# A change to a kernel

A Trainium2 kernel in raw Bass. Each change is traced through the code before it is run; then its result is given, and at the end why.

## The inputs

From the reference program:

~~~python
kernel_name = 'mk_lm_tower_d1_tok_ids768_r4_17db94'
~~~

The reference program's inputs, by name, type and shape:

~~~text
x: int32 [16, 512]
L0_tok_wte: float32 [50257, 192]
L0_tok_W_proj: float32 [512, 192]
L0_tok_ln_w: float32 [192]
L0_tok_ln_b: float32 [192]
L0_tok_W_val: float32 [512, 192]
L0_tok_W_out: float32 [192, 512]
L0_tok_trace0: float32 [8, 64, 64]
L0_attn_w_qkv: float32 [192, 576]
L0_attn_w_out: float32 [192, 192]
L0_ffn_w_fc: float32 [768, 192]
L0_ffn_b_fc: float32 [768]
L0_ffn_w_proj: float32 [192, 768]
L0_ffn_b_proj: float32 [192]
L0_ffn_alpha_e: float32 [3]
L0_ffn_alpha_r: float32 [3]
~~~

## The kernel

This version passes the check below. Parts that the changes do not touch are left out, as marked.

~~~python
from contextlib import ExitStack
import numpy as np
import concourse.bass as bass
from concourse import mybir
F32 = mybir.dt.float32
BF16 = mybir.dt.bfloat16
F32R = mybir.dt.float32r
I32 = mybir.dt.int32
ACT = mybir.ActivationFunctionType
ALU = mybir.AluOpType
AX_X = mybir.AxisListType.X
P = 128
B, S, D = 16, 512, 192
C = D // 2
CH = 8
TS = S // CH
LAG = 2
NG = TS // 4
NR = NG // 2
TH, TD = 8, 64
NH, HD = 12, 16
NT = S // P
HID, HC = 768, 6
EPS = 1e-5
DECAY = 0.99
UPDATE = 0.1 / (B * (S - LAG))
SCALE = float(D) ** -0.5
EMBED = [96, 144, 192]
RATIO = [2, 3, 4]
QPARTS = [0, 0, 1, 0, 1, 2]
KPARTS = [0, 1, 0, 2, 1, 0]
ST = 6 * HD
MAXIMA = NH * NT
STEPS = 24
LATE_MAX_AT = 0
H0_AT = (1, 2)
KEYS_AT = (3, 4)
NORM_AT = (5, 6)
PROJECT_AT = (8, 10, 11, 12)
LAST_SUMS_AT = 9
SUMS_AT = (13, 21)
HEADS_AT = (14, 15)
OUT_AT = (16, 19)
EARLY_MAX_AT = 17
VALUES_AT = (6, 10, 14, 18, 22)
LAST_VALUES_AT = 1
MAX_AT = [(int(s != KEYS_AT[0]), int(s in VALUES_AT + (LAST_VALUES_AT,)), int(s in VALUES_AT + (LAST_VALUES_AT,)),
           int(s in H0_AT + PROJECT_AT + OUT_AT), int(s in PROJECT_AT + (SUMS_AT[1] - 2,))) for s in range(STEPS)]
assert sum(sum(counts) for counts in MAX_AT) == MAXIMA
MAX_ALONE = [(0, 0, 0, 2, 2) if s in PROJECT_AT else (0, 0, 0, 0, 16 * (abs(s - EARLY_MAX_AT) == 1))
             for s in range(STEPS)]
LOTS = [(0, 8), (8, NH)]
# ... lines 53 to 55 left out
MIX_STEPS = 17 + 9 + 1
RSQRT_SEED = 0x5F3759DF
NEWTON = 3
RSQRT_STEPS = 1 + 3 * NEWTON
def wait(eng, sem, value):
    if not (isinstance(value, int) and value <= 0):
        eng.wait_ge(sem, value)
def wait_apart(eng, sem, value, passed):
    wait(eng, sem, value)
    if not isinstance(value, int):
        eng.sem_inc(passed, 1)
def tower(nc, ids, wte, wpT, wvT, wpN, woT, t0T, lnw, lnb, wqk, wout, w0T, bfc, w1T, bproj,
          al_e, al_r, out):
    lnx_d = nc.dram_tensor("lnx_d", [B, C, 2, S], F32).ap()
    parts_d = nc.dram_tensor("parts_d", [3, 4 * C, S], BF16).ap()
    h0_d = nc.dram_tensor("h0_d", [B, P, NT * D], F32).ap()
    y_d = nc.dram_tensor("y_d", [B, P, NT * D], F32).ap()
    with ExitStack() as top:
        places = {}
        def sb(name, shape, dt, ctx=top):
            places[name] = -(-nc.sbuf_base // 32) * 32
            return ctx.enter_context(nc.sbuf_tensor(name, shape, dt))
        def sem(name):
            return top.enter_context(nc.semaphore(name))
        ps = top.enter_context(nc.psum_tensor("ps", [P, 8, 512], F32))
        ident = sb("ident", [P, P], F32)
        M = sb("M", [C, 2, D], F32)
# ... lines 83 to 117 left out
        def step(dve, ins):
            chain[0] += 1
            ins.then_inc(v_mix, 1)
            dve.wait_ge(v_mix, chain[0])
        def mix_rooms(dve):
            for room in (c0[:, :, :], c1[:, :, :], c0b[:, :], c1b[:, :]):
                step(dve, dve.memset(room, 0.0))
        def mix_start(dve):
            dve.wait_ge(d_al, 32)
            for i in range(3):
                step(dve, dve.tensor_scalar(a[:, 3 * i:3 * i + 3], ar[:, :], ae[:, i:i + 1], None, ALU.mult))
            dve.wait_ge(g_mask, 12)
            step(dve, dve.tensor_scalar(ema[:, :], a[0:C, :], em[:, 0:1], None, ALU.mult))
            for ij in range(9):
                step(dve, dve.tensor_scalar(hma[:, ij, :], hm[:, ij, :], a[:, ij:ij + 1], None, ALU.mult))
        def mix(dve, ij):
            i, j = ij // 3, ij % 3
            e, h = EMBED[i], RATIO[j] * EMBED[i]
            dve.tensor_scalar(c0[:, 0, 0:h], c0[:, 0, 0:h], a[0:C, ij:ij + 1], None, ALU.add)
            if i:
                upper = a[0:C, ij:ij + 1] if i == 2 else ema[:, ij:ij + 1]
                dve.tensor_scalar(c0[:, 1, 0:h], c0[:, 1, 0:h], upper, None, ALU.add)
            for k in range((h + P - 1) // P):
                dve.tensor_scalar(c1[:, k, 0:e], c1[:, k, 0:e], hma[:, ij, k:k + 1], None, ALU.add)
            dve.tensor_tensor(c0b[:, :], c0b[:, :], hma[:, ij, :], ALU.add)
            step(dve, dve.tensor_scalar(c1b[:, 0:e], c1b[:, 0:e], a[:, ij:ij + 1], None, ALU.add))
        def mix_end(dve):
            dve.wait_ge(d_ffn, 16 * 4)
            dve.tensor_tensor(w0[:, :, :], w0[:, :, :], c0[:, :, :], ALU.mult)
            dve.tensor_tensor(w1[:, :, :], w1[:, :, :], c1[:, :, :], ALU.mult)
            dve.tensor_tensor(b0[:, :], b0[:, :], c0b[:, :], ALU.mult)
            step(dve, dve.tensor_tensor(b1[:, :], b1[:, :], c1b[:, :], ALU.mult))
        with ExitStack() as ph:
            tok = sb("tok", [P, TS + LAG, D], F32, ph)
            xn = sb("xn", [P, 2, 4, D + 2], F32, ph)
            idx = sb("idx", [P, TS], I32, ph)
            keeps = sb("keeps", [P, B], F32, ph)
            keep = sb("keep", [P, 1], F32, ph)
            st = sb("st", [P, 8, 6], F32, ph)
            mv = [sb(f"mv{k}", [P, 8, 2], F32, ph) for k in range(2)]
            ve = [sb(f"ve{k}", [P, 8], F32, ph) for k in range(2)]
            rstd = [sb(f"rstd{k}", [P, 8], F32, ph) for k in range(2)]
            newt = sb("newt", [P, 8], F32, ph)
            zero = sb("zero", [P, D], F32, ph)
            wqk_s = sb("wqk_s", [C, 2, 2 * D], F32, ph)
            wp = sb("wp", [C + 1, 2, TH * TD], F32, ph)
            wv = sb("wv", [C, 2, TH * TD], F32, ph)
            wpn = sb("wpn", [2 * TD, TH // 2, D], F32, ph)
            wo = sb("wo", [TD, TH, D], F32, ph)
            t0 = sb("t0", [TD, TH, TD], F32, ph)
            lw = sb("lw", [C, 2], F32, ph)
            lb = sb("lb", [C, 2], F32, ph)
            bcol = sb("bcol", [C, 2, C + 1], F32, ph)
            G = sb("G", [C + 1, 2, D], F32, ph)
            U = sb("U", [C, 2, TH * TD], F32, ph)
            trace = sb("trace", [TD, TH, TD], F32, ph)
            X = sb("X", [2 * TD, TH // 2, D], F32, ph)
            gath = [sem(f"gath{k}") for k in range(4)]
# ... lines 176 to 188 left out
            v_wp = sem("v_wp")
            t_m = sem("t_m")
            c_m = sem("c_m")
            lnx = wide[0:C, :].rearrange("p (c n) -> p c n", c=2)
            tr = [[ps[0:C, 2 * k + c, :].rearrange("p (t q) -> p t q", t=4) for c in range(2)] for k in range(2)]
            G_ps = [ps[0:C, 4, 0:D], ps[0:C + 1, 5, 0:D]]
            trace_ps = ps[0:TD, 6, :].rearrange("p (h q) -> p h q", h=TH)
            X_ps = ps[:, 0:TH // 2, 0:D]
            M_ps = ps[0:C, 4:6, 0:D]
            def tile_of(t):
                return tok[:, bass.ds(t, 1), :].rearrange("p o f -> p (o f)")
            block = ph.enter_context(nc.Block())
            @block.sync
            def _(sp):
                sp.dma_start(idx[:, :], ids).then_inc(d_idx, 16)
                for to, of in ((lw[:, :], lnw), (lb[:, :], lnb), (wp[0:C, :, :], wpT), (wv[:, :, :], wvT),
                               (wpn[:, :, :], wpN), (wo[:, :, :], woT), (t0[:, :, :], t0T), (wqk_s[:, :, :], wqk),
                               (wout_s[:, :, :], wout)):
                    sp.dma_start(to, of).then_inc(d_const, 16)
                for to, of in ((w0[:, :, :], w0T), (w1[:, :, :], w1T), (b0[:, :], bfc),
                               (b1[:, :], bproj.to_broadcast([P, D]))):
                    sp.dma_start(to, of).then_inc(d_ffn, 16)
                sp.dma_start(ae[:, :], al_e.to_broadcast([P, 3])).then_inc(d_al, 16)
                sp.dma_start(ar[:, :], al_r.to_broadcast([P, 3])).then_inc(d_al, 16)
                sp.wait_ge(gath[0], 64)
                sp.dma_start(tok[0:P - 1, TS:TS + LAG, :], tok[1:P, 0:LAG, :]).then_inc(d_tail, 16)
                sp.dma_start(tok[P - 1:P, TS:TS + LAG, :], tok[0:1, 0:LAG, :]).then_inc(d_tail, 16)
                sp.wait_ge(a_ln, 2 * NG)
                sp.dma_start(lnxb[:, :, 1:S], lnx[:, :, 0:S - 1]).then_inc(d_x, 16)
                for b in range(B // 2):
                    sp.dma_start(lnx_d[b, :, :, :], lnx[:, :, b * S:(b + 1) * S]).then_inc(d_lnx[b // 4], 16)
            @block.gpsimd
            def _(pool):
                pool.memset(ident[:, :], 0.0).then_inc(g_const, 1)
                pool.memset(keeps[:, :], 1.0).then_inc(g_const, 1)
                pool.memset(half[:, :], -0.5).then_inc(g_const, 1)
                pool.memset(lnxb[:, :, 0:1], 0.0).then_inc(g_const, 1)
                pool.wait_ge(g_const, 4)
                pool.affine_select(out=ident[:, :], in_=ident[:, :], compare_op=ALU.not_equal, fill=1.0,
                                   base=0, pattern=[[-1, P]], channel_multiplier=1).then_inc(g_const, 1)
                pool.affine_select(out=keeps[:, :], in_=keeps[:, :], compare_op=ALU.not_equal, fill=0.0,
                                   base=-(CH - 1), pattern=[[-CH, B]], channel_multiplier=1).then_inc(g_const, 1)
                pool.wait_ge(d_idx, 16)
                for t in range(TS):
                    if t % 4 == 0:
                        wait(pool, gath[t // 4 % 4], 64 * (t // 16))
                    pool.indirect_dma_start(out=tok[:, t, :], out_offset=None, in_=wte,
                                            in_offset=bass.IndirectOffsetOnAxis(ap=idx[:, t:t + 1], axis=0)
                                            ).then_inc(gath[t // 4 % 4], 16)
                pool.memset(hm[:, :, :], 1.0).then_inc(g_mask, 1)
                pool.wait_ge(g_mask, 1)
                pool.memset(em[:, :], 1.0).then_inc(g_mask, 1)
                pool.wait_ge(g_mask, 2)
                pool.affine_select(out=em[:, :], in_=em[:, :], compare_op=ALU.is_ge, fill=0.0,
                                   base=EMBED[1] - C - 1, pattern=[[0, 1]], channel_multiplier=-1).then_inc(g_mask, 1)
                for ij in range(9):
                    pool.wait_ge(g_mask, 3 + ij)
                    pool.affine_select(out=hm[:, ij, :], in_=hm[:, ij, :], compare_op=ALU.is_ge, fill=0.0,
                                       base=RATIO[ij % 3] * EMBED[ij // 3] - 1, pattern=[[-P, HC]],
                                       channel_multiplier=-1).then_inc(g_mask, 1)
                pool.wait_ge(a_ln, 2 * NG)
                for b in range(B // 2, B):
                    pool.dma_start(lnx_d[b, :, :, :], lnx[:, :, b * S:(b + 1) * S]).then_inc(d_lnx[b // 4], 16)
            @block.scalar
            def _(act):
                act.wait_ge(d_const, 16 * 9)
                with act.Fori(0, NG // 2) as it:
                    for k in range(2):
                        g = 2 * it + k
                        act.wait_ge(t_tr, g + 1)
                        for c in range(2):
                            view = lnx[:, c, :].rearrange("p (q t) -> p t q", t=TS)
                            act.activation(view[:, bass.ds(4 * g, 4), :], tr[k][c], ACT.Identity,
                                           scale=lw[:, c:c + 1], bias=lb[:, c:c + 1]).then_inc(a_ln, 1)
                act.wait_ge(t_m, 1)
                for i in range(2):
                    act.copy(G[0:C + i, i, :], G_ps[i]).then_inc(c_m, 1)
                act.wait_ge(t_m, 2)
                for i in range(2):
                    act.copy(U[:, i, :], ps[0:C, i, :]).then_inc(c_m, 1)
                act.wait_ge(t_m, 4)
                act.copy(X[:, :, :], X_ps).then_inc(c_m, 1)
                act.wait_ge(t_m, 5)
                act.copy(M[:, :, :], M_ps).then_inc(c_m, 1)
            @block.vector
            def _(dve):
                dve.memset(xn[:, :, :, D:D + 1], 1.0).then_inc(v_ch, 1)
                dve.memset(zero[:, :], 0.0).then_inc(v_ch, 1)
                dve.memset(bcol[:, :, :], 0.0).then_inc(v_ch, 1)
                mix_rooms(dve)
                dve.wait_ge(v_ch, 3)
                dve.wait_ge(d_const, 16 * 9)
                dve.tensor_copy(bcol[:, :, C:C + 1], lb[:, :].rearrange("p (c o) -> p c o", o=1)).then_inc(v_bcol, 1)
                dve.wait_ge(t_bw, 1)
                for c in range(2):
                    dve.tensor_scalar(wp[0:C, c, :], wp[0:C, c, :], lw[:, c:c + 1], None, ALU.mult).then_inc(v_wp, 1)
                dve.tensor_copy(wp[C:C + 1, 1, :], ps[C:C + 1, 6, :]).then_inc(v_wp, 1)
# ... lines 286 to 290 left out
                def statistics(r, k, it, i):
                    wait(dve, gath[2 * k + i], 64 * (it + 1))
                    for j in range(4):
                        dve.bn_stats(st[:, 4 * i + j, :], tile_of(8 * r + 4 * i + j)).then_inc(v_st, 1)
                def variances(r, k):
                    wait_apart(dve, v_st, 8 * r + 8, passed)
                    wait_apart(dve, v_xn, 8 * (r - 1), passed)
                    for j in range(8):
                        dve.bn_aggr(mv[k][:, j, :], st[:, j, :]).then_inc(v_ag, 1)
                    dve.wait_ge(v_ag, 8 * r + 8)
                    dve.tensor_scalar(ve[k][:, :], mv[k][:, :, 1], EPS, None, ALU.add).then_inc(v_var, 1)
# ... lines 302 to 323 left out
                def pair(r, k, k_next, it_next):
                    statistics(r + 1, k_next, it_next, 0)
                    normalise(r, k)
                    statistics(r + 1, k_next, it_next, 1)
                    variances(r + 1, k_next)
                    deviations(r + 1, k_next)
# ... lines 330 to 343 left out
                dve.tensor_scalar(tok[:, TS:TS + LAG, :], tok[:, TS:TS + LAG, :], keep[:, 0:1], None,
                                  ALU.mult).then_inc(v_ag, 4)
                normalise(NR - 1, 1)
                mix_start(dve)
                for ij in range(4):
                    mix(dve, ij)
                dve.wait_ge(t_m, 3)
                dve.scalar_tensor_tensor(out=trace[:, :, :], in0=trace_ps, scalar=UPDATE, in1=t0[:, :, :],
                                         op0=ALU.mult, op1=ALU.add).then_inc(c_m, 1)
                for ij in range(4, 9):
                    mix(dve, ij)
            @block.tensor
            def _(pe):
                pe.wait_ge(v_bcol, 1)
                for c in range(2):
                    last = pe.matmul(ps[0:C + 1, 6, :], bcol[:, c, :], wp[0:C, c, :], start=(c == 0), stop=(c == 1))
                last.then_inc(t_bw, 1)
                pe.matmul(G_ps[0], zero[:, 0:C], zero[:, :], start=True, stop=False).then_inc(t_G, 1)
                pe.matmul(G_ps[1], zero[:, 0:C + 1], zero[:, :], start=True, stop=False).then_inc(t_G, 1)
                pe.wait_ge(g_const, 5)
                def group(g, k):
                    pe.wait_ge(v_xn, 4 * g + 4)
                    wait(pe, a_ln, 2 * (g - 1))
                    for c in range(2):
                        for j in range(4):
                            last = pe.transpose(tr[k][c][:, j, :], xn[:, k, j, c * C:(c + 1) * C], ident[:, :])
                    last.then_inc(t_tr, 1)
                    pe.wait_ge(v_ag, 4 * (g + 2))
                    for j in range(4):
                        later = tile_of(4 * g + j + LAG)
                        pe.matmul(G_ps[0], xn[:, k, j, 0:C], later, start=False, stop=False)
                        last = pe.matmul(G_ps[1], xn[:, k, j, C:D + 1], later, start=False, stop=False)
                    last.then_inc(t_G, 1)
                group(0, 0)
                group(1, 1)
                with pe.Fori(1, NG // 2) as it:
                    group(2 * it, 0)
                    group(2 * it + 1, 1)
                pe.matmul(G_ps[0], zero[:, 0:C], zero[:, :], start=False, stop=True)
                pe.matmul(G_ps[1], zero[:, 0:C + 1], zero[:, :], start=False, stop=True).then_inc(t_m, 1)
                pe.wait_ge(c_m, 2)
                pe.wait_ge(v_wp, 4)
                pe.wait_ge(a_ln, 2 * NG)
                for i in range(2):
                    for c in range(2):
                        last = pe.matmul(ps[0:C, i, :], G[0:C + c, c, i * C:(i + 1) * C], wp[0:C + c, c, :],
                                         start=(c == 0), stop=(c == 1))
                last.then_inc(t_m, 1)
                pe.wait_ge(c_m, 4)
                for h in range(TH):
                    for c in range(2):
                        last = pe.matmul(trace_ps[:, h, :], wv[:, c, h * TD:(h + 1) * TD],
                                         U[:, c, h * TD:(h + 1) * TD], start=(c == 0), stop=(c == 1))
                last.then_inc(t_m, 1)
                pe.wait_ge(c_m, 5)
                for h in range(TH):
                    last = pe.matmul(X_ps[TD * (h % 2):TD * (h % 2 + 1), h // 2, :], trace[:, h, :], wo[:, h, :],
                                     start=True, stop=True)
                last.then_inc(t_m, 1)
                pe.wait_ge(c_m, 6)
                for i in range(2):
                    for h in range(TH // 2):
                        last = pe.matmul(M_ps[:, i, :], wpn[:, h, i * C:(i + 1) * C], X[:, h, :],
                                         start=(h == 0), stop=(h == TH // 2 - 1))
                last.then_inc(t_m, 1)
        h0 = sb("h0", [P, NT, D], F32)
        z = y = sb("z_or_y", [P, NT, D], F32)
# ... lines 411 to 429 left out
        E = wide[:, 0:16 * S].rearrange("p (u j i n) -> p u j i n", u=2, j=4, i=2)
# ... lines 431 to 433 left out
        ROWS = ST + 2
# ... lines 435 to 452 left out
        t_qk, a_exp = sem("t_qk"), sem("a_exp")
        t_pv = sem("t_pv")
        a_o, t_to = sem("a_o"), sem("t_to")
        v_rc, v_nm = sem("v_rc"), sem("v_nm")
# ... lines 457 to 459 left out
        def tiles(room, k):
            return room[:, k * NT * D:(k + 1) * NT * D].rearrange("p (t e) -> p t e", t=NT)
# ... lines 462 to 467 left out
        def over(name, shape, dt, at):
            return nc.alloc_sbuf_tensor_at(name, shape, dt, offset=at)
# ... lines 470 to 492 left out
        def load_sums(sp, n, k):
            wait(sp, f_h, n - 1)
            for to, of in ((hin[k], h0_d), (yin[k], y_d)):
                sp.dma_start(to.rearrange("p t e -> p (t e)"),
                             of[bass.ds(n, 1), :, :].rearrange("o p m -> (o p) m")).then_inc(f_ld[k], 16)
# ... lines 498 to 510 left out
        def ffn_deviations(pool, n):
            pool.wait_ge(f_var, n + 1)
            pool.tensor_tensor(rstd3[:, :], ve3[:, :], half[:, 0:NT], ALU.pow).then_inc(f_rstd, 1)
        def ffn_normalise(dve, n, k):
            dve.wait_ge(f_rstd, n + 1)
            wait(dve, f_zt, 2 * n)
            for t in range(NT):
                dve.tensor_scalar(fz[:, t, :], hs[k][:, t, :], mv3[:, t, 0:1], rstd3[:, t:t + 1],
                                  ALU.subtract, ALU.mult).then_inc(f_z, 1)
        def ffn_transpose(pe, n, c):
            width = (P, D - P)[c]
            if c == 0:
                pe.wait_ge(f_z, NT * n + NT)
                wait(pe, f_zl, 3 * n)
            for t in range(NT):
                last = pe.transpose(ps[0:width, 4 + c, t * P:(t + 1) * P], fz[:, t, c * P:c * P + width], ident[:, :])
            last.then_inc(f_zt, 1)
        def ffn_high(act, n, k, c):
            width = (P, D - P)[c]
            act.wait_ge(f_zt, 2 * n + c + 1)
            if c == 0:
                wait(act, f_up, HC * (n - 1))
            act.copy(zc[k][0:width, c, :], ps[0:width, 4 + c, :]).then_inc(f_zh, 1)
        def ffn_low(dve, n, k):
            half_p = P // 2
            dve.wait_ge(f_zh, 2 * n + 2)
            for to, (at, c) in zip(((half_p, 1), (0, 2), (half_p, 2)), ((0, 0), (half_p, 0), (0, 1))):
                dve.tensor_tensor(zc[k][to[0]:to[0] + half_p, to[1], :], ps[at:at + half_p, 4 + c, :],
                                  zc[k][at:at + half_p, c, :].bitcast(F32), ALU.subtract).then_inc(f_zl, 1)
        attention = ExitStack()
        block = attention.enter_context(nc.Block())
        @block.sync
        def _(sp):
            def load_x(n):
                wait_apart(sp, t_h0, 2 * n, passed)
                sp.dma_start(lnxb[:, :, 1:S], lnx_d[bass.ds(n, 1), :, :, 0:S - 1].rearrange("o p c t -> (o p) c t")
                             ).then_inc(d_x, 16)
            def store_h0(n):
                wait_apart(sp, a_h0, 2 * n + 2, passed)
                sp.dma_start(h0_d[bass.ds(n, 1), :, :].rearrange("o p m -> (o p) m"),
                             h0[:, :, :].rearrange("p t e -> p (t e)")).then_inc(d_h0, 16)
            def store_part(n, r):
                for g in range(3):
                    wait_apart(sp, d_st[g], 192 * n, passed)
                sp.wait_ge((a_hi, v_mid, p_lo)[r], (4, 2, 2)[r] * (n + 1))
                sp.dma_start(parts_d[r, :, :].rearrange("(c p) t -> p c t", p=C),
                             part[r][:, :, :]).then_inc(d_pt[r], 16)
# ... lines 558 to 566 left out
            def load_max(n, par, lot):
                lo, hi = LOTS[lot]
                sp.wait_ge(v_m, 2 * n + lot + 1)
                wait(sp, t_qk, STEPS * (n - 1))
                for r in range(2):
                    sp.dma_start(qs[par][ST + r:ST + r + 1, lo:hi, :], mrow[lot][:, r, :]).then_inc(d_m[lot], 16)
            def store_y(n):
                wait_apart(sp, a_y, 2 * n + 2, passed)
                sp.dma_start(y_d[bass.ds(n, 1), :, :].rearrange("o p m -> (o p) m"),
                             y[:, :, :].rearrange("p t e -> p (t e)")).then_inc(d_y, 16)
            def sequence(b, par, ahead=True, first=False, front=True, last=False):
                load_max(b, par, 1)
                if front:
                    store_h0(b + 2)
                if ahead:
                    load_x(b + 3)
                if front:
                    store_part(b + 2, 0)
                    load_stacks(b + 2, par, 0, 0)
                if not last:
                    load_max(b + 1, 1 - par, 0)
                if front:
                    for r in (1, 2):
                        store_part(b + 2, r)
                    for r in (1, 2):
                        load_stacks(b + 2, par, 0, r)
                if not first:
                    store_y(b - 1)
                if front:
                    for g in (1, 2):
                        for r in range(3):
                            load_stacks(b + 2, par, g, r)
# ... lines 599 to 626 left out
            sp.wait_ge(d_h0, 16)
            sp.wait_ge(d_y, 16)
            load_sums(sp, 0, 0)
            sp.wait_ge(p_w0c, 1)
            for to, at, of, frm, n in W0_PIECES:
                part_w = (w0_hi, w0_lo)[to // 3]
                sp.dma_start(w0c[at:at + n, to, :].bitcast(F32), part_w[frm:frm + n, of, :].bitcast(F32)).then_inc(d_w0c, 16)
            sequence(B - 1, 1, ahead=False, front=False, last=True)
            store_y(B - 1)
            sp.wait_ge(d_h0, 16 * B)
            sp.wait_ge(d_y, 16 * B)
        @block.gpsimd
        def _(pool):
            def norm(n):
                for i in range(2):
                    pool.wait_ge(v_v2, 2 * n + i + 1)
                    pool.tensor_tensor(rstd2[:, 2 * i:2 * i + 2], ve2[:, 2 * i:2 * i + 2], half[:, 0:2],
                                       ALU.pow).then_inc(p_r2, 1)
            def split(n):
                for w in range(2):
                    pool.wait_ge(a_hi, 4 * n + 2 * w + 2)
                    wait(pool, v_mid, 2 * n)
                    pool.tensor_tensor(rest[:, 2 * w:2 * w + 2, :], x[:, 2 * w:2 * w + 2, :],
                                       part[0][:, 2 * w:2 * w + 2, :], ALU.subtract).then_inc(p_rest, 1)
                for w in range(2):
                    pool.wait_ge(v_mid, 2 * n + w + 1)
                    wait(pool, d_pt[2], 16 * n)
                    pool.tensor_tensor(part[2][:, 2 * w:2 * w + 2, :], rest[:, 2 * w:2 * w + 2, :],
                                       part[1][:, 2 * w:2 * w + 2, :], ALU.subtract).then_inc(p_lo, 1)
            pool.memset(ks[0][ST:ROWS, :, :], 1.0).then_inc(g_ones, 1)
            for k in range(2):
                pool.wait_ge(g_ones, 1 + k)
                pool.memset(kaug[k][:, :, :, HD:2 * HD], 1.0).then_inc(g_ones, 1)
            pool.wait_ge(g_ones, 3)
            for n in range(2):
                norm(n)
                split(n)
            for k in range(4):
                pool.wait_ge(d_lnx[k], 64)
            pool.wait_ge(p_lo, 4)
            pool.memset(ks[1][ST:ROWS, :, :], 1.0).then_inc(g_ones, 1)
            pool.wait_ge(g_ones, 4)
            pool.wait_ge(v_mix, MIX_STEPS)
            pool.tensor_copy(w0_hi[:, :, :], w0[:, :, :]).then_inc(p_w0, 1)
            pool.wait_ge(p_w0, 1)
            pool.tensor_tensor(w0_lo[:, :, :], w0[:, :, :], w0_hi[:, :, :].bitcast(F32),
                               ALU.subtract).then_inc(p_w0, 1)
            norm(2)
            split(2)
            with pool.Fori(3, B) as n:
                norm(n)
                split(n)
            pool.wait_ge(t_qk, STEPS * (B - 1))
            pool.memset(w0c[P // 2:P, 4, :].bitcast(F32), 0.0).then_inc(p_w0c, 1)
            pool.wait_ge(p_w0c, 1)
            pool.tensor_copy(w1c[:, :, 0, :], w1[:, :, :]).then_inc(p_w1c, 1)
            pool.wait_ge(p_w1c, 1)
            pool.tensor_tensor(w1c[:, :, 1, :], w1[:, :, :], w1c[:, :, 0, :].bitcast(F32),
                               ALU.subtract).then_inc(p_w1c, 1)
            ffn_deviations(pool, 0)
        @block.scalar
        def _(act):
            def h0_copy(n, i, bank=7):
                act.wait_ge(t_h0, 2 * n + i + 1)
                if i == 0:
                    wait(act, v_z, NT * n)
                    wait(act, d_h0, 16 * n)
                act.copy(h0[:, 2 * i:2 * i + 2, :],
                         ps[:, bank, 0:2 * D].rearrange("p (t e) -> p t e", t=2)).then_inc(a_h0, 1)
            def zh_copy(n, c, bank=7):
                act.wait_ge(t_zt, 2 * n + c + 1)
                wait(act, t_pr, 4 * n)
                act.copy(zT_hi[:, c, :], ps[0:C, bank, :]).then_inc(a_zh, 1)
# ... lines 700 to 708 left out
            def k_copy(n, par, c):
                act.wait_ge(t_kt, 2 * n + c + 1)
                wait(act, t_pv, 6 * (n - 1))
                act.copy(kaug[par][:, :, 6 * c:6 * c + 6, 0:HD],
                         mb[:, 0:NT * C].rearrange("p (t h d) -> p t h d", t=NT, h=6)).then_inc(a_kt, 1)
            def y_copy(n, i):
                act.wait_ge(t_op, 2 * n + i + 1)
                wait(act, d_y, 16 * n)
                act.copy(y[:, 2 * i:2 * i + 2, :],
                         mb[:, 0:2 * D].rearrange("p (t e) -> p t e", t=2)).then_inc(a_y, 1)
            def exp(b, s):
                u = s // 4
                act.wait_ge(t_qk, STEPS * b + s + 1)
                if s % 4 == 0:
                    wait(act, t_pv, 6 * b + u - 1)
                act.activation(E[:, u % 2, s % 4, :, :], ps[:, 2 * (s % 2):2 * (s % 2) + 2, :], ACT.Exp,
                               scale=SCALE).then_inc(a_exp, 1)
            def o_copy(n, g):
                act.wait_ge(t_pv, 6 * n + 2 * g + 2)
                wait(act, t_to, 3 * n + g)
                act.copy(o[:, :], ps[:, 6, :]).then_inc(a_o, 1)
            def aT_copy(n, c):
                act.wait_ge(t_at, 2 * n + c + 1)
                wait(act, t_op, 2 * n)
                act.copy(aT[:, c, :], mb[0:C, :]).then_inc(a_at, 1)
            def sequence(b, par, main=True, first=False, front=True, last=False):
                for s in range(STEPS):
                    if main:
                        exp(b, s)
                        if s in (VALUES_AT[1], VALUES_AT[3]):
                            o_copy(b, s // 8 - 1)
                    if s == LAST_VALUES_AT and not first:
                        o_copy(b - 1, 2)
                    if s in H0_AT and front:
                        h0_copy(b + 2, H0_AT.index(s))
                    if s in KEYS_AT and not last:
                        k_copy(b + 1, 1 - par, KEYS_AT.index(s))
                    if s in NORM_AT and front:
                        zh_copy(b + 2, NORM_AT.index(s))
                    if s in PROJECT_AT and front:
                        x_copy(b + 2, PROJECT_AT.index(s))
                    if s in HEADS_AT and not first:
                        aT_copy(b - 1, HEADS_AT.index(s))
                    if s in OUT_AT and not first:
                        y_copy(b - 1, OUT_AT.index(s))
# ... lines 754 to 768 left out
            sequence(B - 3, 1)
            sequence(B - 2, 0, front=False)
            sequence(B - 1, 1, front=False, last=True)
            o_copy(B - 1, 2)
            for c in range(2):
                aT_copy(B - 1, c)
            for i in range(2):
                y_copy(B - 1, i)
            act.wait_ge(t_pr, 4 * B)
            for c in range(2):
                ffn_high(act, 0, 0, c)
        @block.vector
        def _(dve):
            def norm(n, i):
                dve.wait_ge(a_h0, 2 * n + i + 1)
                for t in (2 * i, 2 * i + 1):
                    dve.bn_stats(st2[:, t, :], h0[:, t, :]).then_inc(v_s2, 1)
                wait_apart(dve, v_s2, NT * n + 2 * i + 2, passed)
                for t in (2 * i, 2 * i + 1):
                    dve.bn_aggr(mv2[:, t, :], st2[:, t, :]).then_inc(v_a2, 1)
                dve.wait_ge(v_a2, NT * n + 2 * i + 2)
                dve.tensor_scalar(ve2[:, 2 * i:2 * i + 2], mv2[:, 2 * i:2 * i + 2, 1], EPS, None,
                                  ALU.add).then_inc(v_v2, 1)
            def normalise(n, i):
# ... lines 793 to 799 left out
            def z_low(n, c, bank=7):
                dve.wait_ge(a_zh, 2 * n + c + 1)
                dve.tensor_tensor(zT_lo[:, c, :], ps[0:C, bank, :], zT_hi[:, c, :].bitcast(F32),
                                  ALU.subtract).then_inc(v_zl, 1)
            def middle(n, w):
                dve.wait_ge(p_rest, 2 * n + w + 1)
                wait(dve, d_pt[1], 16 * n)
                dve.tensor_copy(part[1][:, 2 * w:2 * w + 2, :], rest[:, 2 * w:2 * w + 2, :]).then_inc(v_mid, 1)
            def maxima(n, k):
                dve.wait_ge(t_mx, MAXIMA * n + k + 1)
                if k % (8 * NT) == 0:
                    wait(dve, t_mt, 2 * n - 1 + k // (8 * NT))
                dve.tensor_reduce(mx[:, k % NT, k // NT:k // NT + 1], ps[:, 4 + k % 2, :], AX_X,
                                  ALU.max).then_inc(v_mx, 1)
# ... lines 814 to 821 left out
            def weigh(n, par, g):
                heads = mb[:, :].rearrange("p (t h c) -> p t h c", t=NT, h=4)
                dve.wait_ge(t_to, 3 * n + g + 1)
                dve.reciprocal(recip[:, :, :, :], heads[:, :, :, HD:HD + 1]).then_inc(v_rc, 1)
                dve.wait_ge(v_rc, 3 * n + g + 1)
                wait(dve, t_at, 2 * (n - 1))
                dve.tensor_tensor(at[par][:, :, 64 * g:64 * (g + 1)].rearrange("p t (h d) -> p t h d", h=4),
                                  heads[:, :, :, 0:HD], recip[:, :, :, :].to_broadcast([P, NT, 4, HD]),
                                  ALU.mult).then_inc(v_nm, 1)
            def sequence(b, par, main=True, first=False, front=True, last=False):
                k = 0
                for s in range(STEPS):
                    counts = (MAX_AT if main else MAX_ALONE)[s]
                    for place in range(5):
                        if place == 3 and s == H0_AT[1] and front:
                            norm(b + 2, 0)
                        if place == 4:
                            if s == LATE_MAX_AT and main:
                                max_rows(b, 1)
                            if s == H0_AT[1] + 1 and front:
                                norm(b + 2, 1)
                                if not main:
                                    mix_end(dve)
                                normalise(b + 2, 0)
                                normalise(b + 2, 1)
                            if s in NORM_AT and front:
                                z_low(b + 2, NORM_AT.index(s))
                            if s == LAST_SUMS_AT and not first:
                                weigh(b - 1, 1 - par, 2)
                            if s in (PROJECT_AT[1] + 2, PROJECT_AT[3] + 3) and front:
                                middle(b + 2, (s - PROJECT_AT[1]) // 3)
                            if s in SUMS_AT and main:
                                weigh(b, par, SUMS_AT.index(s))
                            if s == EARLY_MAX_AT and not last:
                                max_rows(b + 1, 0)
                        if not last:
                            for _ in range(counts[place]):
                                maxima(b + 1, k)
                                k += 1
# ... lines 861 to 872 left out
                sequence(2 * it, 0)
                sequence(2 * it + 1, 1)
            sequence(B - 4, 0)
            sequence(B - 3, 1)
            sequence(B - 2, 0, front=False)
            sequence(B - 1, 1, front=False, last=True)
            dve.wait_ge(t_kt, 2 * B)
            ffn_variances(dve, 0, 0)
            ffn_normalise(dve, 0, 0)
            weigh(B - 1, 1, 2)
            ffn_low(dve, 0, 0)
        @block.tensor
        def _(pe):
            def h0_tiles(n, i, t, bank=7):
                if i == 0 and t == 0:
                    pe.wait_ge(d_x, 16 * n + 16)
                for c in range(2):
                    last = pe.matmul(ps[:, bank, t * D:(t + 1) * D],
                                     lnxb[:, c, (2 * i + t) * P:(2 * i + t + 1) * P], M[:, c, :],
                                     start=(c == 0), stop=(c == 1))
                if t == 1:
                    last.then_inc(t_h0, 1)
            def z_transpose(n, c, bank=7):
                pe.wait_ge(v_z, NT * n + NT)
                for t in range(NT):
                    last = pe.transpose(ps[0:C, bank, t * P:(t + 1) * P], z[:, t, c * C:(c + 1) * C], ident[:, :])
                last.then_inc(t_zt, 1)
# ... lines 900 to 907 left out
            def k_transpose(n, c):
                pe.wait_ge(a_x, 4 * n + 4)
                for t in range(NT):
                    last = pe.transpose(mb[:, t * C:(t + 1) * C], x[:, 2 + c, t * P:(t + 1) * P], ident[0:C, 0:C])
                last.then_inc(t_kt, 1)
            def max_scores(n, par, k):
                h, t = k // NT, k % NT
                if k % (4 * NT) == 0:
                    pe.wait_ge(d_st[h // 4], 192 * n + 192)
                wait(pe, v_mx, MAXIMA * n + k - 1)
                pe.matmul(ps[:, 4 + k % 2, :], qs[par][0:ST, h, t * P:(t + 1) * P], ks[par][0:ST, h, :],
                          start=True, stop=True).then_inc(t_mx, 1)
            def max_transpose(n, lot):
                lo, hi = LOTS[lot]
                pe.wait_ge(v_mx, MAXIMA * n + NT * hi)
                for t in range(NT):
                    last = pe.transpose(mb[0:hi - lo, t * P:(t + 1) * P], mx[:, t, lo:hi], ident[:, :])
                last.then_inc(t_mt, 1)
# ... lines 926 to 935 left out
            def values(b, par, u, i):
# ... lines 937 to 946 left out
                if i == 1:
                    last.then_inc(t_pv, 1)
            def o_transpose(n, g):
                pe.wait_ge(a_o, 3 * n + g + 1)
                for t in range(NT):
                    last = pe.transpose(mb[:, t * P:(t + 1) * P], o[:, t * P:(t + 1) * P], ident[:, :])
                last.then_inc(t_to, 1)
            def a_transpose(n, par, c):
                pe.wait_ge(v_nm, 3 * n + 3)
                for t in range(NT):
                    last = pe.transpose(mb[0:C, t * P:(t + 1) * P], at[par][:, t, c * C:(c + 1) * C], ident[:, :])
                last.then_inc(t_at, 1)
            def out_tiles(n, i, t):
                if t == 0:
                    pe.wait_ge(a_at, 2 * n + 2)
                for c in range(2):
                    last = pe.matmul(mb[:, t * D:(t + 1) * D], aT[:, c, (2 * i + t) * P:(2 * i + t + 1) * P],
                                     wout_s[:, c, :], start=(c == 0), stop=(c == 1))
                if t == 1:
                    last.then_inc(t_op, 1)
# ... lines 967 to 970 left out
                    def max_products(place):
                        if not last:
                            for j in range(counts[place]):
                                max_scores(b + 1, 1 - par, k + sum(counts[:place]) + j)
# ... lines 975 to 1059 left out
                        max_transpose(b + 1, 0)
                    if s == SUMS_AT[1] and main:
                        if first:
                            pe.wait_ge(v_m, 2 * b + 3)
                        else:
                            pe.wait_ge(a_y, 2 * b)
                        o_transpose(b, 1)
                    if (s in H0_AT + PROJECT_AT and not front) or (s in OUT_AT and first):
                        max_products(3)
                    max_products(4)
                    k += sum(counts)
            for i in range(2):
                for t in range(2):
                    h0_tiles(0, i, t, bank=4 + i)
            for c in range(2):
                z_transpose(0, c, bank=6 + c)
            for c in range(4):
                for k in range(2):
                    project(0, c, k, bank=c)
            sequence(-1, 1, main=False, first=True)
            pe.wait_ge(g_ones, 4)
            sequence(0, 0, first=True)
            sequence(1, 1)
# ... lines 1083 to 1090 left out
                values(B - 1, 1, 5, i)
            pe.wait_ge(v_nm, 3 * B - 1)
            o_transpose(B - 1, 2)
            for c in range(2):
                wait(pe, a_at, c and 2 * (B - 1) + 1)
                a_transpose(B - 1, 1, c)
            for i in range(2):
                wait(pe, a_y, i and 2 * (B - 1) + 1)
                for t in range(2):
                    out_tiles(B - 1, i, t)
                ffn_transpose(pe, 0, i)
        attention.close()
        block = top.enter_context(nc.Block())
        @block.sync
        def _(sp):
            def store(n, k):
                wait_apart(sp, f_res, NT * n + NT, passed)
                sp.dma_start(out[bass.ds(n, 1), :, :].rearrange("o (t p) e -> p (o t) e", p=P),
                             res[k][:, :, :]).then_inc(f_out[k], 16)
            load_sums(sp, 1, 1)
            load_sums(sp, 2, 0)
            load_sums(sp, 3, 1)
            store(0, 0)
            with sp.Fori(0, B // 2 - 2) as it:
                for k in range(2):
                    load_sums(sp, 2 * it + k + 4, k)
                    store(2 * it + k + 1, 1 - k)
            store(B - 3, 1)
            store(B - 2, 0)
            store(B - 1, 1)
            for k in range(2):
                sp.wait_ge(f_out[k], 16 * (B // 2))
        @block.gpsimd
        def _(pool):
            def residual(n, k):
                wait(pool, f_res, NT * (n - 1))
                for t in range(NT):
                    pool.tensor_tensor(hb[k][:, t, :], hs[k][:, t, :], b1[:, :], ALU.add).then_inc(f_hb, 1)
            def low_act(n, k, m):
                pool.wait_ge(f_act, 2 * (HC * n + m) + 2)
                if m == 0:
                    wait(pool, f_dn, NT * (n - 1))
                pool.tensor_tensor(act_lo[k][:, m, :], act_s[k][:, m, :], act_hi[k][:, m, :].bitcast(F32),
                                   ALU.subtract).then_inc(f_lo, 1)
            def sequence(n, k, ahead=2):
                if ahead > 1:
                    ffn_deviations(pool, n + 2)
                for m in range(HC):
                    low_act(n, k, m)
                if ahead > 0:
                    residual(n + 1, 1 - k)
            residual(0, 0)
            ffn_deviations(pool, 1)
            sequence(0, 0)
            sequence(1, 1)
            with pool.Fori(1, B // 2 - 1) as it:
                sequence(2 * it, 0)
                sequence(2 * it + 1, 1)
            sequence(B - 2, 0, ahead=1)
            sequence(B - 1, 1, ahead=0)
        @block.scalar
        def _(act):
            def gelu(n, k, m):
                act.wait_ge(f_up, HC * n + m + 1)
                if m == 0:
                    wait(act, f_lo, HC * (n - 1))
                bank = ps[:, (2 * k + m) % 4, :]
                act.activation(act_s[k][:, m, :], bank, ACT.Gelu_apprx_tanh, bias=b0[:, m:m + 1]).then_inc(f_act, 1)
                if m == 0:
                    wait(act, f_dn, NT * (n - 1))
                act.activation(act_hi[k][:, m, :], bank, ACT.Gelu_apprx_tanh, bias=b0[:, m:m + 1]).then_inc(f_act, 1)
            def sequence(n, k, last=False):
                for m in range(HC):
                    if m == HC - 1 and not last:
                        for c in range(2):
                            ffn_high(act, n + 1, 1 - k, c)
                    gelu(n, k, m)
            sequence(0, 0)
            sequence(1, 1)
            with act.Fori(1, B // 2 - 1) as it:
                sequence(2 * it, 0)
                sequence(2 * it + 1, 1)
            sequence(B - 2, 0)
            sequence(B - 1, 1, last=True)
        @block.vector
        def _(dve):
            def result(n, k, t):
                dve.wait_ge(f_dn, NT * n + t + 1)
                if t == 0:
                    dve.wait_ge(f_hb, NT * n + NT)
                    wait(dve, f_out[k], 8 * (n - k))
                dve.tensor_tensor(res[k][:, t, :], ps[:, 6 + t % 2, 0:D], hb[k][:, t, :], ALU.add).then_inc(f_half, 1)
                dve.wait_ge(f_half, NT * n + t + 1)
                dve.tensor_tensor(res[k][:, t, :], ps[:, 6 + t % 2, D:2 * D], res[k][:, t, :], ALU.add).then_inc(f_res, 1)
            def sequence(n, k, first=False, norms=True):
                if norms:
                    ffn_variances(dve, n + 2, k)
                if not first:
                    result(n - 1, 1 - k, 0)
                ffn_low(dve, n + 1, 1 - k)
                if not first:
                    for t in range(1, NT):
                        result(n - 1, 1 - k, t)
                if norms:
                    ffn_normalise(dve, n + 2, k)
            ffn_variances(dve, 1, 1)
            ffn_normalise(dve, 1, 1)
            sequence(0, 0, first=True)
            sequence(1, 1)
            with dve.Fori(1, B // 2 - 1) as it:
                sequence(2 * it, 0)
                sequence(2 * it + 1, 1)
            sequence(B - 2, 0, norms=False)
            for n, k in ((B - 2, 0), (B - 1, 1)):
                for t in range(NT):
                    result(n, k, t)
        @block.tensor
        def _(pe):
            def up(n, k, m):
                if m == 0:
                    pe.wait_ge(f_zl, 3 * n + 3)
                wait(pe, f_act, 2 * (HC * n + m - 3))
                for j, (w, z_part) in enumerate(W0_USES):
                    last = pe.matmul(ps[:, (2 * k + m) % 4, :], w0c[:, w, m * P:(m + 1) * P], zc[k][:, z_part, :],
                                     start=(j == 0), stop=(j == len(W0_USES) - 1))
                last.then_inc(f_up, 1)
            def down(n, k, t):
                wait(pe, f_res, NT * n + t - 1)
                bank = ps[:, 6 + t % 2, 0:2 * D]
                for m in range(HC):
                    if t == 0:
                        pe.wait_ge(f_lo, HC * n + m + 1)
                    pe.matmul(bank, act_hi[k][:, m, t * P:(t + 1) * P],
                              w1c[:, m, :, :].rearrange("p a e -> p (a e)"), start=(m == 0), stop=False)
                    last = pe.matmul(bank[:, 0:D], act_lo[k][:, m, t * P:(t + 1) * P], w1c[:, m, 0, :],
                                     start=False, stop=(m == HC - 1))
                last.then_inc(f_dn, 1)
            def sequence(n, k, first=False, last=False):
                for m in range(HC):
                    if m == HC - 1 and not last:
                        for c in range(2):
                            ffn_transpose(pe, n + 1, c)
                    up(n, k, m)
                if not first:
                    for t in range(NT):
                        down(n - 1, 1 - k, t)
            pe.wait_ge(d_w0c, 16 * len(W0_PIECES))
            pe.wait_ge(p_w1c, 2)
            sequence(0, 0, first=True)
            sequence(1, 1)
            with pe.Fori(1, B // 2 - 1) as it:
                sequence(2 * it, 0)
                sequence(2 * it + 1, 1)
            sequence(B - 2, 0)
            sequence(B - 1, 1, last=True)
            for t in range(NT):
                down(B - 1, 1, t)
# ... lines 1248 to 1261 left out
_INS = ['x', 'L0_tok_wte', 'L0_tok_W_proj', 'L0_tok_ln_w', 'L0_tok_ln_b', 'L0_tok_W_val', 'L0_tok_W_out',
        'L0_tok_trace0', 'L0_attn_w_qkv', 'L0_attn_w_out', 'L0_ffn_w_fc', 'L0_ffn_b_fc', 'L0_ffn_w_proj',
        'L0_ffn_b_proj', 'L0_ffn_alpha_e', 'L0_ffn_alpha_r']
def kernel(**inputs):
# ... lines 1266 to 1269 left out
    ins = {k: nc.dram_tensor(k, v.shape, mybir.dt.from_np(v.dtype), kind="ExternalInput").ap()
           for k, v in arrays.items()}
    out = nc.dram_tensor("out", (B, S, D), F32, kind="ExternalOutput").ap()
# ... lines 1273 to 1276 left out
~~~

## The check

Each version is built for the chip and then run in the instruction-level simulator with its race detector on. The run must end, and the outputs must be finite and agree with the reference within bounds. A version can fail by a data race, a semaphore race, a deadlock, NaN or inf, wrong values, a read of memory that it has not written, or a refusal by the build. The simulator fills memory that was never written with NaN and refuses most reads of bytes that still belong to an earlier tile. The race detector takes semaphore waits and drains, with what follows from them, as order. Queue order serves between TensorE's matmuls and transposes, except in the row-tile case below; on another engine it does not order a compute instruction's write after an earlier compute instruction's read, whatever the distance. It also counts as data races, when nothing orders them, two engines on one PSUM bank and 32-partition quadrant, reads included; two matmuls from different row tiles of one tiling mode into one bank and quadrant; and two Pool instructions in which different Q7 cores both read or both write the same 16 partitions, the cores being counted from each operand's start partition. A wait on an engine's compute instruction covers its earlier compute instructions. Most reads of SBUF or PSUM bytes last written under another tensor's name are refused, padding included.

## Change 1, to the kernel above

~~~diff
--- before.py
+++ after.py
@@ -197,9 +197,7 @@
             M_ps = ps[0:C, 4:6, 0:D]
             def tile_of(t):
                 return tok[:, bass.ds(t, 1), :].rearrange("p o f -> p (o f)")
-            block = ph.enter_context(nc.Block())
-            @block.sync
-            def _(sp):
+            def token_sync(sp):
                 sp.dma_start(idx[:, :], ids).then_inc(d_idx, 16)
                 for to, of in ((lw[:, :], lnw), (lb[:, :], lnb), (wp[0:C, :, :], wpT), (wv[:, :, :], wvT),
                                (wpn[:, :, :], wpN), (wo[:, :, :], woT), (t0[:, :, :], t0T), (wqk_s[:, :, :], wqk),
@@ -217,8 +215,7 @@
                 sp.dma_start(lnxb[:, :, 1:S], lnx[:, :, 0:S - 1]).then_inc(d_x, 16)
                 for b in range(B // 2):
                     sp.dma_start(lnx_d[b, :, :, :], lnx[:, :, b * S:(b + 1) * S]).then_inc(d_lnx[b // 4], 16)
-            @block.gpsimd
-            def _(pool):
+            def token_gpsimd(pool):
                 pool.memset(ident[:, :], 0.0).then_inc(g_const, 1)
                 pool.memset(keeps[:, :], 1.0).then_inc(g_const, 1)
                 pool.memset(half[:, :], -0.5).then_inc(g_const, 1)
@@ -249,8 +246,7 @@
                 pool.wait_ge(a_ln, 2 * NG)
                 for b in range(B // 2, B):
                     pool.dma_start(lnx_d[b, :, :, :], lnx[:, :, b * S:(b + 1) * S]).then_inc(d_lnx[b // 4], 16)
-            @block.scalar
-            def _(act):
+            def token_scalar(act):
                 act.wait_ge(d_const, 16 * 9)
                 with act.Fori(0, NG // 2) as it:
                     for k in range(2):
@@ -270,8 +266,7 @@
                 act.copy(X[:, :, :], X_ps).then_inc(c_m, 1)
                 act.wait_ge(t_m, 5)
                 act.copy(M[:, :, :], M_ps).then_inc(c_m, 1)
-            @block.vector
-            def _(dve):
+            def token_vector(dve):
                 dve.memset(xn[:, :, :, D:D + 1], 1.0).then_inc(v_ch, 1)
                 dve.memset(zero[:, :], 0.0).then_inc(v_ch, 1)
                 dve.memset(bcol[:, :, :], 0.0).then_inc(v_ch, 1)
@@ -352,8 +347,7 @@
                                          op0=ALU.mult, op1=ALU.add).then_inc(c_m, 1)
                 for ij in range(4, 9):
                     mix(dve, ij)
-            @block.tensor
-            def _(pe):
+            def token_tensor(pe):
                 pe.wait_ge(v_bcol, 1)
                 for c in range(2):
                     last = pe.matmul(ps[0:C + 1, 6, :], bcol[:, c, :], wp[0:C, c, :], start=(c == 0), stop=(c == 1))
@@ -537,10 +531,7 @@
             for to, (at, c) in zip(((half_p, 1), (0, 2), (half_p, 2)), ((0, 0), (half_p, 0), (0, 1))):
                 dve.tensor_tensor(zc[k][to[0]:to[0] + half_p, to[1], :], ps[at:at + half_p, 4 + c, :],
                                   zc[k][at:at + half_p, c, :].bitcast(F32), ALU.subtract).then_inc(f_zl, 1)
-        attention = ExitStack()
-        block = attention.enter_context(nc.Block())
-        @block.sync
-        def _(sp):
+        def attention_sync(sp):
             def load_x(n):
                 wait_apart(sp, t_h0, 2 * n, passed)
                 sp.dma_start(lnxb[:, :, 1:S], lnx_d[bass.ds(n, 1), :, :, 0:S - 1].rearrange("o p c t -> (o p) c t")
@@ -635,8 +626,7 @@
             store_y(B - 1)
             sp.wait_ge(d_h0, 16 * B)
             sp.wait_ge(d_y, 16 * B)
-        @block.gpsimd
-        def _(pool):
+        def attention_gpsimd(pool):
             def norm(n):
                 for i in range(2):
                     pool.wait_ge(v_v2, 2 * n + i + 1)
@@ -684,8 +674,7 @@
             pool.tensor_tensor(w1c[:, :, 1, :], w1[:, :, :], w1c[:, :, 0, :].bitcast(F32),
                                ALU.subtract).then_inc(p_w1c, 1)
             ffn_deviations(pool, 0)
-        @block.scalar
-        def _(act):
+        def attention_scalar(act):
             def h0_copy(n, i, bank=7):
                 act.wait_ge(t_h0, 2 * n + i + 1)
                 if i == 0:
@@ -777,8 +766,7 @@
             act.wait_ge(t_pr, 4 * B)
             for c in range(2):
                 ffn_high(act, 0, 0, c)
-        @block.vector
-        def _(dve):
+        def attention_vector(dve):
             def norm(n, i):
                 dve.wait_ge(a_h0, 2 * n + i + 1)
                 for t in (2 * i, 2 * i + 1):
@@ -881,8 +869,7 @@
             ffn_normalise(dve, 0, 0)
             weigh(B - 1, 1, 2)
             ffn_low(dve, 0, 0)
-        @block.tensor
-        def _(pe):
+        def attention_tensor(pe):
             def h0_tiles(n, i, t, bank=7):
                 if i == 0 and t == 0:
                     pe.wait_ge(d_x, 16 * n + 16)
@@ -1099,10 +1086,11 @@
                 for t in range(2):
                     out_tiles(B - 1, i, t)
                 ffn_transpose(pe, 0, i)
-        attention.close()
         block = top.enter_context(nc.Block())
         @block.sync
         def _(sp):
+            token_sync(sp)
+            attention_sync(sp)
             def store(n, k):
                 wait_apart(sp, f_res, NT * n + NT, passed)
                 sp.dma_start(out[bass.ds(n, 1), :, :].rearrange("o (t p) e -> p (o t) e", p=P),
@@ -1122,6 +1110,8 @@
                 sp.wait_ge(f_out[k], 16 * (B // 2))
         @block.gpsimd
         def _(pool):
+            token_gpsimd(pool)
+            attention_gpsimd(pool)
             def residual(n, k):
                 wait(pool, f_res, NT * (n - 1))
                 for t in range(NT):
@@ -1150,6 +1140,8 @@
             sequence(B - 1, 1, ahead=0)
         @block.scalar
         def _(act):
+            token_scalar(act)
+            attention_scalar(act)
             def gelu(n, k, m):
                 act.wait_ge(f_up, HC * n + m + 1)
                 if m == 0:
@@ -1174,6 +1166,8 @@
             sequence(B - 1, 1, last=True)
         @block.vector
         def _(dve):
+            token_vector(dve)
+            attention_vector(dve)
             def result(n, k, t):
                 dve.wait_ge(f_dn, NT * n + t + 1)
                 if t == 0:
@@ -1206,6 +1200,8 @@
                     result(n, k, t)
         @block.tensor
         def _(pe):
+            token_tensor(pe)
+            attention_tensor(pe)
             def up(n, k, m):
                 if m == 0:
                     pe.wait_ge(f_zl, 3 * n + 3)
~~~

### Trace

1. The hunks, in order.
   - Hunk 1: the first `nc.Block()` (entered on `ph`) goes, and its sync body becomes `token_sync`. It touches `idx`, `tok`, `lnxb`, `lnx_d`, `d_x`, `d_lnx`.
   - Hunks 2 to 5: the gpsimd, scalar, vector and tensor bodies become `token_gpsimd`, `token_scalar`, `token_vector` and `token_tensor`. They touch `xn`, `wp`, `wv`, `G`, `U`, `trace`, `X`, `M`, PSUM banks 0 to 6, and `t_m`, `c_m`, `a_ln`.
   - Hunk 6: `attention = ExitStack()` and its Block go, and the sync body becomes `attention_sync`.
   - Hunks 7 to 10: the other four attention bodies become functions. They touch `h0`, `ks`, `kaug`, `qs` and banks 0 to 7.
   - Hunk 11: `attention.close()` goes, and the last block's sync body calls the two functions first.
   - Hunks 12 to 15: the other four engines do the same.
   - No instruction, wait or increment inside a body changes.

2. What goes with the removed blocks. Before, each engine's token stream ended at the end of one Block, and its attention stream began in another. After, each engine runs token, attention and final code as one stream. No explicit wait replaces the two boundaries, so any order that rested on a boundary must now come from the waits inside the streams or, between TensorE's matmuls and transposes, from queue order.

3. Does late calling rebind a name? The token bodies are closures over `tower`, now run after the attention names are set. The token names are `st`, `mv`, `ve`, `rstd`, `wp`, `G`, `U`, `X`, `M`, `lnx`, `tr`. The attention names in print are `st2`, `mv2`, `ve2`, `rstd2`, `x`, `o`, `at`, `mb`, `E`, `z`, `y`. Python is case-sensitive, so `X` and `x` differ. Helpers such as `norm` and `sequence` are local to each function. The printed lines show no collision. Part of the allocation code is left out.

4. The `t_m` and `c_m` chain at the end of the token work. PE raises `t_m` to 1 after G, 2 after U, 3 after the trace, 4 after X and 5 after M. On the other side, `c_m` gets two from the G copies (2), two from the U copies (4), one from DVE's `scalar_tensor_tensor` (5), one from `act.copy(X[:, :, :], X_ps)` (6) and one from `act.copy(M[:, :, :], M_ps)` (7). PE's last wait on it is `pe.wait_ge(c_m, 6)`, before the M matmuls. In the printed lines nobody waits for 7.

5. Who reads M next? `attention_tensor` starts, after its definitions, with `h0_tiles(0, i, t, bank=4 + i)`. For i = 0, t = 0 its only wait is `pe.wait_ge(d_x, 16 * n + 16)`, that is `d_x >= 16`. Then it runs `pe.matmul(ps[:, bank, ...], lnxb[...], M[:, c, :], ...)`. Does `d_x >= 16` imply that M is copied? The first increment of `d_x` comes from the DMA `sp.dma_start(lnxb[:, :, 1:S], lnx[:, :, 0:S - 1])`, which waits for `a_ln >= 2 * NG` = 32. ACT raises `a_ln` in its Fori, before the G, U, X and M copies. So `d_x` can be 16 while `c_m` is still 0. The suspicion stands: nothing orders PE's read of M after ACT's write of it.

6. Could another semaphore carry that order? Between the M matmuls' `last.then_inc(t_m, 1)` and `h0_tiles(0, 0, 0)`, PE's stream holds only the wait on `d_x`. The sync stream's increment of `d_x` followed waits on `gath[0]` and `a_ln` alone. ACT's M copy waits for `t_m >= 5`, which orders it after the M matmuls but before nothing on PE. On a real schedule PE goes straight on while ACT's copy is still waking, so M may even be read before its first write.

7. The banks in the same place. `M_ps = ps[0:C, 4:6, 0:D]` lies in banks 4 and 5, partitions 0 to 95. ACT's copy reads it. `h0_tiles(0, 0, ...)` writes bank 4 and `h0_tiles(0, 1, ...)` writes bank 5, over partitions 0 to 127. So TensorE writes and ScalarE reads share bank 4, quadrants 0 to 2, with no order between them. The Trainium skill's PSUM page says that two engines on one bank and quadrant collide and that the hardware does not arbitrate. This is a second unordered pair, on every schedule.

8. The SBUF of `ph`. It closes before `h0 = sb("h0", ...)`, so the later tensors reuse its bytes. The room holds `tok` (66 * 192 * 4 = 50688 bytes a partition), `xn` (6208), `wp` and `wv` (4096 each), and others. Printed h0 and `z` (3072 each) start at its base. Is the first attention write ordered after the token reads? `attention_gpsimd` begins `pool.memset(ks[0][ST:ROWS, :, :], 1.0)` and then the `kaug` memsets. Just before them Pool has waited for `a_ln >= 32` and issued eight DMAs. PE may still be reading `wv`, `wpn`, `wo`. The offsets of `ks` and `kaug` are left out, so which token tensor they cover cannot be settled. It remains a possible second fault, which could also show as a refused read.

9. `h0` over the first tiles of `tok`. `h0_copy(0, 0)` waits for `t_h0 >= 1`, raised by PE after its last G matmul, and every TensorE read of `tok` comes earlier in that queue. The DVE statistics fed `v_xn` and `v_ag`, for which PE waits. This pair is closed by `act.wait_ge(t_h0, 2 * n + i + 1)`.

10. `lnx` and `E` share `wide`. The stores into `lnx_d` read `lnx`. Pool waits `d_lnx[k] >= 64` for all four, and only then raises `g_ones` to 4. PE waits `g_ones >= 4` before `sequence(0, 0, first=True)`, so the first exp, which needs `t_qk`, follows. That closes.

11. The second boundary. At the end of attention `up(0, 0, 0)` writes bank 0 after `d_w0c`, `p_w1c` and `f_zl` waits, and those chains start after attention's scores. `down` writes bank 6, which the last `o_copy` reads; `o_transpose` waited for `a_o` before. `residual(0, 0)` on Pool, `wait(pool, f_res, NT * (n - 1))` with n = 0, has no wait and reads `hs[0]`. Pool's earlier `ffn_deviations(pool, 0)` waits for `f_var >= 1`, and by its name that follows the load of those sums, though those lines are left out. Open, but not needed.

12. Can the streams deadlock? Each engine's order of its own instructions is unchanged and waits were only removed, so no new cycle forms. Semaphore values stay the same.

13. Weighing. Steps 5 and 7 are certain on every schedule: ACT's `act.copy(M[:, :, :], M_ps)` races with PE's `h0_tiles` through M in SBUF and through banks 4 and 5. Step 8 is possible, with a refused read as its other face, and an unwritten M is the other face of step 5. The forecast is that the check stops at a data race around the token-to-attention handover.

Verdict before the run: it fails with a data race (chance of passing: 2 in 100).

### Result

The version read memory that it had not written, or went out of bounds.

~~~text
RuntimeError: Attempt to read data for sbuf tensor M (id: 7) accessed memory that's uninitialized
~~~

## Why change 1 failed

Another version passed the same check. Against the failing version:

~~~diff
--- before.py
+++ after.py
@@ -643,6 +643,7 @@
                     wait(pool, d_pt[2], 16 * n)
                     pool.tensor_tensor(part[2][:, 2 * w:2 * w + 2, :], rest[:, 2 * w:2 * w + 2, :],
                                        part[1][:, 2 * w:2 * w + 2, :], ALU.subtract).then_inc(p_lo, 1)
+            pool.wait_ge(t_m, 5)
             pool.memset(ks[0][ST:ROWS, :, :], 1.0).then_inc(g_ones, 1)
             for k in range(2):
                 pool.wait_ge(g_ones, 1 + k)
@@ -1055,6 +1056,7 @@
                         max_products(3)
                     max_products(4)
                     k += sum(counts)
+            pe.wait_ge(c_m, 7)
             for i in range(2):
                 for t in range(2):
                     h0_tiles(0, i, t, bank=4 + i)
@@ -1129,6 +1131,7 @@
                     low_act(n, k, m)
                 if ahead > 0:
                     residual(n + 1, 1 - k)
+            pool.wait_ge(t_pv, 6 * B)
             residual(0, 0)
             ffn_deviations(pool, 1)
             sequence(0, 0)
~~~

The message names tensor `M`. Its only printed write is ACT's `act.copy(M[:, :, :], M_ps)`, after `act.wait_ge(t_m, 5)`. That copy raises `c_m` to 7: two G copies, two U copies, the trace and X make 6.

After the change PE issues the M matmuls, which raise `t_m` to 5, and goes straight into `h0_tiles(0, 0, 0, bank=4)`, whose only wait is `d_x >= 16`. That count comes from a DMA gated on `a_ln >= 2 * NG` = 32, which ACT reaches before any G, U, X or M copy. So the first matmul reads `M[:, c, :]` before ACT has written it, and the simulator refuses the read.

In the original kernel the end of the token Block stood between the copy and attention; no printed semaphore wait did.

The repair's `pe.wait_ge(c_m, 7)` cures it. It also orders ACT's read of banks 4 and 5 before `h0_tiles` writes them. The deciding rule, engines run independently and order only through semaphores, is stated by the Trainium skill's architecture page; the refusal of unwritten memory is the check's.

A chip would be harmed: the matmul would use stale bytes of `M`, and TensorE writing bank 4 while ScalarE reads it can collide (not run).

The trace in hindsight. Steps 5 to 7 found the unordered pair; step 13 chose the wrong kind of failure. Step 6 had said "M may even be read before its first write", but step 13 demoted that to "the other face" and forecast a race. `M` has one printed write, and PE, with `d_x` met early, needs only to issue the next matmul while ACT must first see `t_m` reach 5 and then copy. On that timing the read comes first, so the unwritten read meets the check before the race is reported.

Step 12's "waits were only removed" is loose: no printed wait went, only Block boundaries.

Step 8's suspicion about Pool's memsets matches a wait the passing version adds, `pool.wait_ge(t_m, 5)`, so that version does not leave the early start; whether bytes overlapped stays unprinted. Step 11 left `residual(0, 0)` open; the passing version adds `pool.wait_ge(t_pv, 6 * B)` before it. Its "those chains start after attention's scores" holds only for `f_zl`: the `d_w0c` and `p_w1c` chains start at `pool.wait_ge(t_qk, STEPS * (B - 1))`, which passes before the last sequence's scores.

To carry over. When Blocks are merged into one stream per engine, find for each tensor handed across the old boundary the semaphore wait that orders its first read after its write. If the tensor has only one write and the reader can run ahead, expect an unwritten read before a race.
